# A change to a kernel

A Trainium2 kernel in raw Bass. Each change is traced through the code before it is run; then its result is given, and at the end why.

## The inputs

From the reference program:

~~~python
kernel_name = 'mk_macaron_d4_jaxref_r8_e5b5d1'
~~~

The reference program's inputs, by name, type and shape:

~~~text
L0_attn_hidden_states: float32 [1, 1024, 256]
L0_attn_Wq: float32 [128, 256]
L0_attn_Wk: float32 [32, 256]
L0_attn_Wv: float32 [32, 256]
L0_attn_Wo: float32 [256, 128]
L0_attn_v_emb0: float32 [128]
L0_attn_v_emb1: float32 [128]
L0_attn_tau: float32 []
L0_ffn_wq_gate: int32 [704, 256]
L0_ffn_s_gate: float32 [704]
L0_ffn_wq_up: int32 [704, 256]
L0_ffn_s_up: float32 [704]
L0_ffn_wq_down: int32 [256, 704]
L0_ffn_s_down: float32 [256]
L1_attn_A_log: float32 [256, 16]
L1_attn_x_proj_w: float32 [32, 256]
L1_attn_x_proj_b: float32 [32]
L1_attn_dt_proj_w: float32 [256, 256]
L1_attn_dt_proj_b: float32 [256]
L1_attn_out_proj_w: float32 [256, 256]
L1_attn_out_proj_b: float32 [256]
L1_ffn_w_router: float32 [256, 16]
L1_ffn_we1: float32 [16, 256, 128]
L1_ffn_we3: float32 [16, 256, 128]
L1_ffn_we2: float32 [16, 128, 256]
L1_ffn_ws1: float32 [256, 512]
L1_ffn_ws3: float32 [256, 512]
L1_ffn_ws2: float32 [512, 256]
L2_attn_Wq: float32 [192, 256]
L2_attn_Wk: float32 [192, 256]
L2_attn_Wv: float32 [384, 256]
L2_attn_Wb: float32 [6, 256]
L2_attn_Wa: float32 [6, 256]
L2_attn_A_log: float32 [6]
L2_attn_dt_bias: float32 [6]
L2_attn_conv_wq: float32 [192, 4]
L2_attn_conv_wk: float32 [192, 4]
L2_attn_conv_wv: float32 [384, 4]
L2_attn_Wg: float32 [384, 256]
L2_attn_norm_w: float32 [64]
L2_attn_Wo: float32 [256, 384]
L2_ffn_ln_w: float32 [256]
L2_ffn_ff_ln_w: float32 [256]
L2_ffn_wq: float32 [256, 2048]
L2_ffn_wk: float32 [256, 512]
L2_ffn_wv: float32 [256, 512]
L2_ffn_wo: float32 [2048, 256]
L2_ffn_wg: float32 [256, 16]
L2_ffn_w1: float32 [16, 256, 256]
L2_ffn_w3: float32 [16, 256, 256]
L2_ffn_w2: float32 [16, 256, 256]
L3_attn_A_l: float32 [32, 32]
L3_attn_r_l: float32 [1]
L3_attn_B_l: float32 [32, 32]
L3_attn_C_l: float32 [32, 32]
L3_ffn_Wr: float32 [256, 8]
L3_ffn_Wg: float32 [8, 256, 256]
L3_ffn_Wu: float32 [8, 256, 256]
L3_ffn_Wd: float32 [8, 256, 256]
~~~

## The kernel

This version passes the check below. Parts that the changes do not touch are left out, as marked.

~~~python
from contextlib import ExitStack
import concourse.bass as bass
import numpy as np
from concourse import mybir
F32 = mybir.dt.float32
F32R = mybir.dt.float32r
BF16 = mybir.dt.bfloat16
I32 = mybir.dt.int32
ALU = mybir.AluOpType
ACT = mybir.ActivationFunctionType
AX = mybir.AxisListType
P = 128
T = 1024
D = 256
NT = T // P
KD = D // P
HALF = 512
# ... lines 18 to 45 left out
    def sb(self, name, shape, dt=F32):
        return self.stack.enter_context(self.nc.sbuf_tensor(name + self.tag, shape, dt))
    def ps(self, name, shape):
        return self.stack.enter_context(self.nc.psum_tensor(name + self.tag, shape, F32))
    def sem(self, name):
        s = self.nc.alloc_semaphore(name + self.tag)
        self.sems.append(s)
        return s
# ... lines 54 to 91 left out
class Norm:
    def __init__(self, s, core, kind, weight=None):
# ... lines 94 to 96 left out
        self.rows = s.sb("rows", [P, NT, D]) if kind == "both" else core.xn
# ... lines 98 to 107 left out
        if weight is not None:
            self.wcol = s.sb("wcol", [P, KD])
            self.w_loaded = s.sem("norm_weight_loaded")
    def load(self, sp):
        if self.weight is not None:
            sp.dma_start(self.wcol[:], self.core.dram[self.weight]).then_inc(self.w_loaded, 16)
    def tiles(self, half):
        return slice(half * 4, half * 4 + 4)
    def dve(self, dve):
# ... lines 117 to 129 left out
        for half in range(NH):
# ... lines 131 to 140 left out
            for t in range(half * 4, half * 4 + 4, 2):
# ... lines 142 to 144 left out
                else:
                    r = int(self.kind == "both")
# ... lines 147 to 149 left out
    def act(self, act, between=lambda: None):
# ... lines 151 to 164 left out
        for half in range(NH):
            act.wait_ge(self.shift_ready, half + 1)
            for t in range(half * 4 + 1, half * 4 + 4, 2):
                r = int(self.kind == "both")
# ... lines 169 to 192 left out
def layernorm(core, kind="plain", weight=None):
# ... lines 194 to 197 left out
    with s.block() as block:
# ... lines 199 to 202 left out
        def _(dve):
            norm.dve(dve)
            for half in range(NH):
                dve.wait_ge(norm.turned, half + 1)
                if weight is None:
# ... lines 208 to 214 left out
        def _(act):
            norm.act(act)
            if weight is not None:
                act.wait_ge(norm.w_loaded, 16)
            for half in range(NH):
                act.wait_ge(norm.turned, half + 1)
                nc.scalar.activation(xnT[:, 0, half * HALF:(half + 1) * HALF], psT[:, half, 0, :], ACT.Copy,
                                     scale=norm.wcol[:, 0:1] if weight is not None else 1.0)
        if kind == "both":
# ... lines 224 to 230 left out
class Router:
    def __init__(self, s, core, name, experts, top, gain, rest=0, rest_gain=0.0):
# ... lines 233 to 247 left out
        (self.loaded, self.rounded, self.split, self.lgT_ps, self.lgT_sb, self.logits, self.rel, self.exps, self.gates, self.gT_ps, self.gT_sb,
# ... lines 249 to 263 left out
    def round_weights(self, act):
        act.wait_ge(self.loaded, 16)
        self.nc.scalar.activation(self.w[0][:], self.wr[:], ACT.Copy).then_inc(self.rounded, 1)
    def split_weights(self, dve):
        if self.rest:
            self.nc.vector.memset(self.restrow[:], self.rest_gain).then_inc(self.rest_set, 1)
        dve.wait_ge(self.rounded, 1)
# ... lines 271 to 332 left out
def norm_ffn(core, weights, chunks, gates_per_pair, routing=None, kind="plain", norm_weight=None):
# ... lines 334 to 339 left out
    W = 3 * D
# ... lines 341 to 375 left out
    def cols(half):
        return slice(half * HALF, (half + 1) * HALF)
    with s.block() as block:
# ... lines 379 to 429 left out
        def _(pe):
# ... lines 431 to 434 left out
            def up(i, u, first):
# ... lines 436 to 444 left out
                for g in range(2):
                    for n, (wp, xp, k) in enumerate(terms):
                        last = nc.tensor.matmul(psU[:, u % 2, g, :], wp[:, j, g * D + k * P:g * D + (k + 1) * P],
                                                xp[:, k, cols(half)], start=n == 0, stop=n == len(terms) - 1)
# ... lines 449 to 487 left out
        def _(act):
# ... lines 489 to 509 left out
            if norm_weight is not None:
                act.wait_ge(norm.w_loaded, 16)
            for half in range(NH):
                act.wait_ge(norm.turned, half + 1)
                for k in range(KD):
                    nc.scalar.activation(xr[0][:, k, cols(half)], psU[:, half, k, :], ACT.Copy,
                                         scale=norm.wcol[:, k:k + 1] if norm_weight is not None else 1.0).then_inc(x_round, 1)
# ... lines 517 to 551 left out
        def _(dve):
# ... lines 553 to 555 left out
            for half in range(NH):
                for k in range(KD):
                    dve.wait_ge(x_round, 2 * half + k + 1)
                    first_part = xr[0][:, k, cols(half)].bitcast(F32)
                    if norm_weight is None:
                        done = nc.vector.tensor_tensor(xr[1][:, k, cols(half)], psU[:, half, k, :], first_part, ALU.subtract)
                    else:
                        done = nc.vector.scalar_tensor_tensor(xr[1][:, k, cols(half)], psU[:, half, k, :],
# ... lines 564 to 582 left out
            def weigh(i, u, first):
# ... lines 584 to 589 left out
                nc.vector.tensor_tensor(hid[:, u % 2, :], prod[:, u, :], gate[:, j, cols(half)],
# ... lines 591 to 620 left out
def l3_attention(core):
# ... lines 622 to 628 left out
    att = s.sb("att", [P, KD, D])
# ... lines 630 to 632 left out
    psS = s.ps("psS", [P, KD, D])
# ... lines 634 to 639 left out
    with s.block() as block:
# ... lines 641 to 645 left out
        def _(pe):
# ... lines 647 to 651 left out
            for k in range(KD):
                last = nc.tensor.matmul(psS[:, k, :], uw[:, 0, k * P:(k + 1) * P], uw[:, 1, :], start=True,
# ... lines 654 to 664 left out
        def _(act):
# ... lines 666 to 668 left out
            nc.scalar.activation(att[:], psS[:], ACT.Relu).then_inc(relus, 1)
# ... lines 670 to 688 left out
def l1_scan(core):
# ... lines 690 to 725 left out
    with s.block() as block:
# ... lines 727 to 776 left out
        def _(act):
# ... lines 778 to 783 left out
            for c in range(KD):
                for half in range(NH):
                    act.wait_ge(dt_ps, 2 * c + half + 1)
                    to = slice(half * HALF, (half + 1) * HALF)
# ... lines 788 to 847 left out
                dve.wait_ge(dbx_done, u + 1)
                dve.wait_ge(da_done, u + 1)
                if u >= 2:
                    dve.wait_ge(hc_done, u - 1)
                nc.vector.tensor_tensor_scan(hs[:, c, :], whole(psP[:, c, :, :]), dbx[:, c, :], 0.0, ALU.mult,
                                             ALU.add).then_inc(scan_done, 1)
            dve.wait_ge(biased, 1)
            xb = x[:, :, :].rearrange("p (b t) d -> p b (t d)", b=4)
            for b in range(4):
                dve.wait_ge(out_ps, b + 1)
                nc.vector.tensor_tensor(xb[:, b, :], psP[:, b // 2, b % 2, :], xb[:, b, :], ALU.add)
    s.close()
class GroupAttention:
    UNITS = 4 * NT
    ORDER = (4, 3, 5, 2, 6, 1, 7, 0)
    PLACES = 10
    def __init__(self, s, nc, ident, dv, mask, hooks):
        self.nc, self.ident, self.dv, self.mask, self.hooks = nc, ident, dv, mask, hooks
        self.q = s.sb("q_parts", [P, 4, T], F32R)
        self.k = [s.sb(f"k_part{m}", [P, T], F32R) for m in range(2)]
        self.k0 = [s.sb(f"first_keys_part{m}", [P, 2 * P], F32R) for m in range(2)]
        self.v = s.sb("v_parts", [P, NT, P], F32R)
        self.p = s.sb("probs", [P, 4, T])
        self.pT = [s.sb(f"probsT_part{m}", [P, self.PLACES, 4, P], F32R) for m in range(2)]
        self.shift = s.sb("o_second", [dv, HALF])
        self.negmax = s.sb("neg_max", [P, self.UNITS])
        self.rowsum = s.sb("row_sum", [P, self.UNITS])
        self.rinv = s.sb("row_inverse", [P, self.UNITS])
        self.ident16 = s.sb("ident_bf16", [P, P], BF16)
        self.mask16 = s.sb("mask_bf16", [P, P], BF16)
        self.psS = s.ps("psS", [P, 2, 2, HALF])
        self.psT = s.ps("psT", [P, 2, HALF])
        self.psO = s.ps("psO", [P, HALF])
        (self.const16, self.scored, self.maxed, self.exped, self.inverted, self.scaled, self.valued, self.shifted,
         self.kept) = (s.sem(n) for n in (
             "bf16_constants", "scores_done", "max_done", "exp_done", "inverse_done", "probs_scaled", "pv_done",
             "o_second_done", "o_done_plus_one"))
        self.turned = [s.sem(f"transposed{b}") for b in range(2)]
        self.first = [s.sem(f"first_part{b}") for b in range(2)]
        self.emptied = [s.sem(f"second_part{b}") for b in range(2)]
        self.listed = []
        chunk = 0
        for n in range(self.UNITS):
            k = -(-self.blocks(n) // 4)
            self.listed.append(list(range(chunk, chunk + k)))
            chunk += k
        self.per_group, self.per_bank = chunk, chunk // 2
        assert chunk % 2 == 0
    def tile(self, n):
        return self.ORDER[n // 4 % NT]
    def blocks(self, n):
        return self.tile(n) + 1
    def chunks(self, n):
        return [c + self.per_group * (n // self.UNITS) for c in self.listed[n % self.UNITS]]
    def place(self, quad):
        return 0 if quad % 2 else self.PLACES - self.blocks(4 * quad)
    def constants(self, dve):
        nc = self.nc
        nc.vector.tensor_copy(self.ident16[:], self.ident[:])
        nc.vector.tensor_copy(self.mask16[:], self.mask[:]).then_inc(self.const16, 1)
        dve.sem_inc(self.kept, 1)
    def run(self, engine, groups, start, step):
        start()
        for s in range(-6, 0):
            step(0, s, False)
        with engine.Fori(0, groups - 1) as g:
            for s in range(self.UNITS):
                step(g, s, False)
        for s in range(self.UNITS):
            step(groups - 1, s, True)
    def exists(self, n, last):
        return 0 <= n and not (last and n >= self.UNITS)
    def pe(self, pe, groups):
        nc = self.nc
        def scores(g, n, last):
            if not self.exists(n, last):
                return
            self.hooks.before_scores(pe, g, n)
            if n >= 2:
                pe.wait_ge(self.exped, self.UNITS * g + n - 1)
# ... lines 928 to 933 stand in the diff
                nc.tensor.matmul(out[:, 0:w], queries, keys[0][:, b * HALF:b * HALF + w], start=True, stop=False)
# ... lines 935 to 942 stand in the diff
                return
            pe.wait_ge(self.scaled, self.UNITS * g + n + 1)
            for j, c in enumerate(self.chunks(n)):
                if c >= 2:
                    pe.wait_ge(self.emptied[c % 2], self.per_bank * g + c // 2)
                for b in range(4 * j, min(self.blocks(n), 4 * j + 4)):
                    done = nc.tensor.transpose(self.psT[:, c % 2, (b % 4) * P:(b % 4 + 1) * P],
                                               self.p[:, n % 4, b * P:(b + 1) * P], self.ident[:])
                done.then_inc(self.turned[c % 2], 1)
        def values(g, s):
            quad, r = s // 4, s % 4
            if s < 0 or r == 3:
                return
            blocks = self.blocks(s)
            lo, hi = r * blocks // 3, (r + 1) * blocks // 3
            if lo == 0 and hi > 0:
                done = self.chunks(4 * quad + 3)[-1]
                for c in (done - 1, done):
                    pe.wait_ge(self.emptied[c % 2], self.per_bank * g + c // 2 + 1)
                pe.wait_ge(self.kept, NT * g + quad + 1)
            for i in range(lo, hi):
                b = blocks - 1 - i
                self.hooks.before_values(pe, g, quad, b)
                for m in range(2):
                    last = nc.tensor.matmul(
                        self.psO[:], self.v[:, b, :],
                        self.pT[m][:, self.place(quad) + b, :, :].rearrange("p h w -> p (h w)"),
                        start=i == 0 and m == 0, stop=i == blocks - 1 and m == 1)
            if r == 2:
                last.then_inc(self.valued, 1)
        def start():
            scores(0, 0, False)
            scores(0, 1, False)
        def step(g, s, last):
            scores(g, s + 8, last)
            turn(g, s + 4, last)
            values(g, s)
            self.hooks.pe_step(pe, g, s, last)
        self.run(pe, groups, start, step)
    def act(self, act, groups):
        nc = self.nc
        def exp(g, n, last):
            if not self.exists(n, last):
                return
            act.wait_ge(self.maxed, self.UNITS * g + n + 1)
            if n >= 4:
                c = self.chunks(n - 4)[-1]
                act.wait_ge(self.turned[c % 2], self.per_bank * g + c // 2 + 1)
            w, at = self.blocks(n) * P, n % self.UNITS
            scores = self.psS[:, n % 2, :, :].rearrange("p b w -> p (b w)")
            nc.scalar.activation(self.p[:, n % 4, 0:w], scores[:, 0:w], ACT.Exp, bias=self.negmax[:, at:at + 1],
                                 accum_out=self.rowsum[:, at:at + 1]).then_inc(self.exped, 1)
        def step(g, s, last):
            if s % 4 == 3 and s > 0:
                act.wait_ge(self.valued, NT * g + s // 4 + 1)
                act.wait_ge(self.kept, NT * g + s // 4 + 1)
                nc.scalar.activation(self.shift[:], self.psO[64:64 + self.dv, :], ACT.Copy).then_inc(self.shifted, 1)
            exp(g, s + 7, last)
            n = s + 4
            if self.exists(n, last):
                for j, c in enumerate(self.chunks(n)):
                    act.wait_ge(self.turned[c % 2], self.per_bank * g + c // 2 + 1)
                    if n >= 8:
                        act.wait_ge(self.valued, NT * g + n // 4 - 1)
                    out, in_ = self.piece(0, n, j, c)
                    nc.scalar.activation(out, in_, ACT.Copy).then_inc(self.first[c % 2], 1)
            self.hooks.act_step(act, g, s, last)
        self.run(act, groups, lambda: exp(0, 0, False), step)
    def piece(self, m, n, j, c):
        b, e = 4 * j, min(self.blocks(n), 4 * j + 4)
        at = self.place(n // 4)
        return (self.pT[m][:, at + b:at + e, n % 4, :],
                self.psT[:, c % 2, 0:(e - b) * P].rearrange("p (b w) -> p b w", w=P))
    def pool(self, pool, groups):
        def step(g, s, last):
            n = s + 6
            if self.exists(n, last):
                pool.wait_ge(self.inverted, self.UNITS * g + n + 1)
                w, at = self.blocks(n) * P, n % self.UNITS
                self.nc.gpsimd.tensor_tensor(self.p[:, n % 4, 0:w], self.p[:, n % 4, 0:w],
                                             self.rinv[:, at:at + 1].to_broadcast([P, w]),
                                             ALU.mult).then_inc(self.scaled, 1)
            self.hooks.pool_step(pool, g, s, last)
        self.run(pool, groups, lambda: None, step)
    def dve(self, dve, groups):
        nc = self.nc
        def maximum(g, n, last):
            if not self.exists(n, last):
                return
            dve.wait_ge(self.scored, self.UNITS * g + n + 1)
            scores, at = self.psS[:, n % 2, :, :].rearrange("p b w -> p (b w)"), n % self.UNITS
            nc.vector.tensor_reduce(self.negmax[:, at:at + 1], scores[:, 0:self.blocks(n) * P], AX.X, ALU.max,
                                    negate=True).then_inc(self.maxed, 1)
        def start():
            maximum(0, 0, False)
            maximum(0, 1, False)
        def step(g, s, last):
            n = s + 6
            if self.exists(n, last):
                dve.wait_ge(self.exped, self.UNITS * g + n + 1)
                at = n % self.UNITS
                nc.vector.reciprocal(self.rinv[:, at:at + 1], self.rowsum[:, at:at + 1]).then_inc(self.inverted, 1)
            maximum(g, s + 8, last)
            if s % 4 == 3 and s > 0:
                dve.wait_ge(self.shifted, NT * g + s // 4 + 1)
                for half in range(2):
                    pick = lambda ap: ap.rearrange("p (k h w) -> p k h w", h=2, w=P)[:, :, half, :]
                    done = self.hooks.keep(dve, g, self.tile(s), half, pick(self.psO[0:self.dv, :]),
                                           pick(self.shift[:]))
                done.then_inc(self.kept, 1)
            n = s + 4
            if self.exists(n, last):
                for j, c in enumerate(self.chunks(n)):
                    dve.wait_ge(self.first[c % 2], self.per_bank * g + c // 2 + 1)
                    out, in_ = self.piece(1, n, j, c)
                    first, _ = self.piece(0, n, j, c)
                    nc.vector.tensor_tensor(out, in_, first.bitcast(F32), ALU.subtract).then_inc(
                        self.emptied[c % 2], 1)
# ... lines 1061 to 1066 stand in the diff
        pass
    def pe_step(self, pe, g, s, last):
        pass
    def act_step(self, act, g, s, last):
        pass
    def pool_step(self, pool, g, s, last):
        pass
    def dve_step(self, dve, g, s, last):
        pass
class Splits(Hooks):
    PIECES = ((None, 1), (None, 0), (0, 1), (1, 1), (0, 0), (1, 0))
    FIRST_KEYS = len(PIECES)
    ROUND_AT = {20: (0, 1), 21: (2,), 22: (3,), 24: (4,), 25: (5,), 26: (FIRST_KEYS,)}
    SPLIT_AT = {21: 0, 22: 2, 23: 3, 25: 4, 26: 5, 27: FIRST_KEYS}
    def setup(self, s, nc, att, v_all, dv):
        self.nc, self.att, self.v_all, self.dv = nc, att, v_all, dv
        self.rounded, self.split, self.part_split, self.k_split, self.v_round, self.v_split = (s.sem(n) for n in (
            "pieces_rounded", "pieces_split", "even_head_split", "first_keys_split", "v_rounded", "v_split"))
    def before_scores(self, pe, g, n):
        to, n = g + n // 32, n % 32
        if n == 0:
            pe.wait_ge(self.k_split, to + 1)
        if n in (0, 2, 4, 6):
            pe.wait_ge(self.split, 6 * to + 2 + n // 2)
        if n == 28:
            pe.wait_ge(self.split, 6 * to + 6)
    def before_values(self, pe, g, quad, b):
        if quad == 0 and b == self.att.blocks(0) - 1:
            pe.wait_ge(self.v_split, 2 * g + 1)
        if quad == 0 and b == 0:
            pe.wait_ge(self.v_split, 2 * g + 2)
    def split_order(self, i):
        return max(i, 1)
    def pool_split(self, pool, to, i, before):
        pool.wait_ge(self.rounded, 7 * to + i + 1)
        if i == self.FIRST_KEYS:
            pool.wait_ge(self.k_split, to + 1)
        before()
        self.split_piece(pool, to, i).then_inc(self.split, 1)
        pool.wait_ge(self.split, 6 * to + self.split_order(i))
    def round_values(self, to, blocks):
        self.nc.gpsimd.tensor_copy(self.att.v[:, blocks, 0:self.dv],
                                   self.v_all[:, blocks, bass.ds(to * self.dv, self.dv)]).then_inc(self.v_round, 1)
    def split_values(self, dve, to, part, blocks):
        dve.wait_ge(self.v_round, 2 * to + part + 1)
        self.nc.vector.tensor_tensor(self.att.v[:, blocks, 64:64 + self.dv],
                                     self.v_all[:, blocks, bass.ds(to * self.dv, self.dv)],
                                     self.att.v[:, blocks, 0:self.dv].bitcast(F32),
                                     ALU.subtract).then_inc(self.v_split, 1)
    def split_first_keys(self, dve, to):
        dve.wait_ge(self.rounded, 7 * to + 2)
        self.split_piece(dve, to, 1).then_inc(self.k_split, 1)
    def act_start(self, act):
        self.whole_ready(act, 0)
        for i in range(self.FIRST_KEYS + 1):
            self.round_piece(0, i).then_inc(self.rounded, 1)
    def pool_start(self, pool):
        self.round_values(0, slice(1, NT))
        self.round_values(0, slice(0, 1))
        for i in (0, 2, 3, 4, 5, self.FIRST_KEYS):
            self.pool_split(pool, 0, i, lambda: pool.wait_ge(self.v_round, 2))
    def dve_start(self, dve):
        self.split_values(dve, 0, 0, slice(1, NT))
        self.split_values(dve, 0, 1, slice(0, 1))
        self.split_first_keys(dve, 0)
    def act_step(self, act, g, s, last):
        if last or s not in self.ROUND_AT:
            return
        for i in self.ROUND_AT[s]:
            if i == 0:
                self.whole_ready(act, g + 1)
            act.wait_ge(self.att.scored, 32 * g + (28 if i < 4 else 32))
            self.round_piece(g + 1, i).then_inc(self.rounded, 1)
    def pool_step(self, pool, g, s, last):
        if last:
            return
        if s in self.SPLIT_AT:
            self.pool_split(pool, g + 1, self.SPLIT_AT[s], lambda: pool.wait_ge(self.att.scaled, 32 * g + s + 7))
        if s == 28:
            pool.wait_ge(self.att.valued, NT * g + 7)
            self.round_values(g + 1, slice(1, NT))
        if s == 31:
            pool.wait_ge(self.att.valued, NT * g + 8)
            self.round_values(g + 1, slice(0, 1))
    def dve_step(self, dve, g, s, last):
        if last:
            return
        if s == 21:
            self.split_first_keys(dve, g + 1)
        if s == 29:
            self.split_values(dve, g + 1, 0, slice(1, NT))
        if s == 31:
            self.split_values(dve, g + 1, 1, slice(0, 1))
class L2Hooks(Splits):
    PROJECT = (1, 3, 5, 7, 10, 13)
    OUTPUT = (4, 8, 12, 16, 20, 24, 28, 31)
    JOBS = sorted([(s, "project", u) for u, s in enumerate(PROJECT)] + [(s, "output", q) for q, s in enumerate(OUTPUT)])
    UNITS = len(PROJECT)
    SWAPPED_AT = {s + 2: u for u, s in enumerate(PROJECT)}
    ADD_AT = {s + 3: u for u, s in enumerate(PROJECT)}
    def __init__(self, core, s):
        nc = core.nc
        self.core, self.hT, self.acc = core, core.xnT, core.acc
# ... lines 1170 to 1175 stand in the diff
        self.swap = s.sb("qk_swapped", [P, 2, HALF])
        self.whole = s.sb("qk_whole", [P, 6, HALF])
        self.share = s.ps("share", [P, HALF])
        (self.wp_loaded, self.wo_loaded, self.share_ps, self.share_read, self.raw_done, self.rotated,
         self.whole_done) = (s.sem(n) for n in (
             "w_group_loaded", "w_o_loaded", "share_psum", "share_read", "raw_copied", "rotated", "qk_whole_done"))
        self.swap_loaded = [s.sem(f"swap_loaded{i}") for i in range(2)]
    def jobs_before(self, g, s, last):
        jobs = [j for j in self.JOBS if not last or j[1] == "output"]
        return self.UNITS + len(self.JOBS) * g + sum(j[0] < s for j in jobs)
    def job(self, s, last):
        for at, kind, j in self.JOBS:
# ... lines 1188 to 1193 stand in the diff
    def slot(self, u):
        which, half = self.unit(u)
        return 2 * which + half
    def project(self, u, out):
        which, half = self.unit(u)
        at, step = (KD * D, P) if which == 0 else ((which - 1) * P, D)
        for k in range(KD):
            w = at + k * step
            done = self.nc.tensor.matmul(out, self.wp[:, w:w + P], self.hT[:, k, half * HALF:(half + 1) * HALF],
                                         start=k == 0, stop=k == KD - 1)
        done.then_inc(self.share_ps, 1)
    def table(self, u, r):
        half = self.unit(u)[1]
        return self.rope[:, r, half * HALF:(half + 1) * HALF]
    def multiply(self, out, in_, u, r):
        if self.unit(u)[0] == 0:
            return self.nc.vector.tensor_tensor(out, in_, self.table(u, r), ALU.mult)
        return self.nc.vector.scalar_tensor_tensor(out, in_, 0.125, self.table(u, r), ALU.mult, ALU.mult)
    def rotate(self, dve, to, u, bank):
        if u >= 2 or not isinstance(to, int):
            dve.wait_ge(self.whole_done, self.UNITS * to + u - 1)
        dve.wait_ge(self.raw_done, self.UNITS * to + u + 1)
        self.multiply(self.rot[:, u % 2, 0, :], bank, u, 0).then_inc(self.share_read, 1)
    def rotate_swapped(self, dve, to, u):
        dve.wait_ge(self.swap_loaded[u % 2], 64 * (self.UNITS // 2 * to + u // 2 + 1))
        self.multiply(self.rot[:, u % 2, 1, :], self.swap[:, u % 2, :], u, 1).then_inc(self.rotated, 1)
    def copy_raw(self, act, to, u, bank):
        if u >= 2 or not isinstance(to, int):
            act.wait_ge(self.rotated, self.UNITS * to + u - 1)
        self.nc.scalar.activation(self.raw[:, u % 2, :], bank, ACT.Copy).then_inc(self.raw_done, 1)
    def swap_halves(self, sp, to, u):
        sp.wait_ge(self.raw_done, self.UNITS * to + u + 1)
        for b in range(4):
            rows, other = slice(32 * b, 32 * b + 32), slice(32 * (b ^ 1), 32 * (b ^ 1) + 32)
            sp.dma_start(self.swap[rows, u % 2, :], self.raw[other, u % 2, :]).then_inc(self.swap_loaded[u % 2], 16)
    def add(self, pool, to, u):
        pool.wait_ge(self.rotated, self.UNITS * to + u + 1)
        self.nc.gpsimd.tensor_tensor(self.whole[:, self.slot(u), :], self.rot[:, u % 2, 0, :], self.rot[:, u % 2, 1, :],
                                     ALU.add).then_inc(self.whole_done, 1)
    def whole_ready(self, act, to):
        act.wait_ge(self.whole_done, 6 * to + 6)
    def key_parts(self, i):
        if i == self.FIRST_KEYS:
            return self.att.k0[0][:], self.att.k0[1][:], self.whole[:, 0, 0:2 * P]
        half = self.PIECES[i][1]
        cols = slice(half * HALF, (half + 1) * HALF)
        return self.att.k[0][:, cols], self.att.k[1][:, cols], self.whole[:, half, :]
    def is_keys(self, i):
        return i == self.FIRST_KEYS or self.PIECES[i][0] is None
    def round_piece(self, to, i):
        if self.is_keys(i):
            first, _, whole = self.key_parts(i)
            return self.nc.scalar.activation(first, whole, ACT.Copy)
        pair, half = self.PIECES[i]
        cols = slice(half * HALF, (half + 1) * HALF)
        for m in range(2):
            rows = slice(64 * m, 64 * m + 64)
            done = self.nc.scalar.activation(self.att.q[rows, 2 * pair + m, cols],
                                             self.whole[rows, 2 + 2 * pair + half, :], ACT.Copy)
        return done
    def split_piece(self, engine, to, i):
        if self.is_keys(i):
            first, second, whole = self.key_parts(i)
            e = self.nc.vector if i == 1 else self.nc.gpsimd
            return e.tensor_tensor(second, whole, first.bitcast(F32), ALU.subtract)
        pair, half = self.PIECES[i]
        cols = slice(half * HALF, (half + 1) * HALF)
        for m in range(2):
            rows, other = slice(64 * m, 64 * m + 64), slice(64 - 64 * m, 128 - 64 * m)
            if m:
                engine.wait_ge(self.part_split, 4 * to + 2 * (1 - half) + pair + 1)
            done = self.nc.gpsimd.tensor_tensor(self.att.q[other, 2 * pair + m, cols],
                                                self.whole[rows, 2 + 2 * pair + half, :],
                                                self.att.q[rows, 2 * pair + m, cols].bitcast(F32), ALU.subtract)
            if m == 0:
                done.then_inc(self.part_split, 1)
        return done
    def keep(self, dve, g, tile, half, first, second):
        if half == 0:
            q = GroupAttention.ORDER.index(tile)
# ... lines 1274 to 1287 left out
    def pe_step(self, pe, g, s, last):
        if -6 <= s < -1:
            self.project_values(pe, s + 9)
        if s == -1:
            pe.wait_ge(self.v_sb, NT)
        kind, j = self.job(s, last)
        if kind is None or s < 0:
            return
        pe.wait_ge(self.share_read, self.jobs_before(g, s, last))
        if kind == "project":
            if j == 0:
                pe.wait_ge(self.wp_loaded, 16 * g + 32)
            self.project(j, self.share[:])
            return
        if j == 0:
            pe.wait_ge(self.wo_loaded, 16 * g + 16)
        pe.wait_ge(self.att.kept, NT * g + j + 2)
        for k in range(KD):
            done = self.nc.tensor.matmul(self.share[:, 0:D], self.oT[:, k, :], self.wo[:, k, :], start=k == 0,
                                         stop=k == KD - 1)
        done.then_inc(self.share_ps, 1)
    def act_step(self, act, g, s, last):
        super().act_step(act, g, s, last)
        if -6 <= s < -1:
            self.copy_values(act, s + 9)
        kind, u = self.job(s, last)
        if kind == "project" and s >= 0:
            act.wait_ge(self.share_ps, self.jobs_before(g, s, last) + 1)
            self.copy_raw(act, g + 1, u, self.share[:])
    def pool_step(self, pool, g, s, last):
        if s in self.ADD_AT and not last:
            self.add(pool, g + 1, self.ADD_AT[s])
        super().pool_step(pool, g, s, last)
        if s == -2:
            pool.wait_ge(self.v_sb, NT)
            self.round_values(0, slice(1, NT))
            self.round_values(0, slice(0, 1))
    def dve_step(self, dve, g, s, last):
        super().dve_step(dve, g, s, last)
        self.last = last
        if s == -1:
            self.split_values(dve, 0, 0, slice(1, NT))
            self.split_values(dve, 0, 1, slice(0, 1))
        if s in self.SWAPPED_AT and not last:
            self.rotate_swapped(dve, g + 1, self.SWAPPED_AT[s])
        kind, j = self.job(s, last)
        if kind is None or s < 0:
            return
        if kind == "project":
            self.rotate(dve, g + 1, j, self.share[:])
            return
        dve.wait_ge(self.share_ps, self.jobs_before(g, s, last) + 1)
        t = GroupAttention.ORDER[j]
        self.nc.vector.tensor_tensor(self.acc[:, t, :], self.share[:, 0:D], self.acc[:, t, :],
                                     ALU.add).then_inc(self.share_read, 1)
def l2_attention(core):
    nc, s = core.nc, Stage(core)
    x, hT, acc, ident = core.x, core.xnT, core.acc, core.ident
    G, DV = 8, 64
    norm = Norm(s, core, "both", "l2_ln_w")
    att_mask = s.sb("causal_mask", [P, P])
    hooks = L2Hooks(core, s)
    att = GroupAttention(s, nc, ident, DV, att_mask, hooks)
    wv = s.sb("w_v", [P, KD, G * DV])
    v_all = s.sb("v_all", [P, NT, G * DV])
    hooks.setup(s, nc, att, v_all, DV)
    psS = att.psS
    mask_loaded, rope_loaded, wv_loaded, v_ps, v_sb = (s.sem(n) for n in (
        "mask_loaded", "rope_loaded", "w_v_loaded", "v_psum", "v_sbuf"))
    even_ready, odd_ready = s.sem("hT_even_ready"), s.sem("hT_odd_ready")
    hooks.late_banks, hooks.wv, hooks.v_ps, hooks.v_sb = (hooks.share[:], att.psO[:]), wv, v_ps, v_sb
    unit_banks = [psS[:, u // 2, u % 2, :] for u in range(4)] + list(hooks.late_banks)
    with s.block() as block:
        @block.sync
        def _(sp):
            def load(to, tile, name, sem):
                sp.dma_start(tile[:], core.dram[name][to]).then_inc(sem, 16)
            norm.load(sp)
            load(0, hooks.wp, "l2_wgroup", hooks.wp_loaded)
            sp.dma_start(hooks.rope[:], core.dram["l2_rope"]).then_inc(rope_loaded, 16)
            sp.dma_start(att_mask[:], core.dram["l2_mask"]).then_inc(mask_loaded, 16)
            sp.dma_start(wv[:], core.dram["l2_wv"]).then_inc(wv_loaded, 16)
            load(0, hooks.wo, "l2_wo", hooks.wo_loaded)
# ... lines 1371 to 1384 stand in the diff
        def _(pool):
            norm.pool(pool)
            for u in range(3):
                hooks.add(pool, 0, u)
            hooks.pool_split(pool, 0, 0, lambda: None)
            hooks.add(pool, 0, 3)
            hooks.pool_split(pool, 0, 2, lambda: pool.wait_ge(hooks.whole_done, 4))
            for u in (4, 5):
                hooks.add(pool, 0, u)
            for i in (3, 4, 5, hooks.FIRST_KEYS):
                hooks.pool_split(pool, 0, i, lambda: pool.wait_ge(hooks.whole_done, 6))
            att.pool(pool, G)
        @block.tensor
        def _(pe):
            norm.pe(pe, lambda half, k: psS[:, half, k, :])
            pe.wait_ge(hooks.wp_loaded, 16)
            for u in range(hooks.UNITS):
                if u == 0:
                    pe.wait_ge(even_ready, NH)
                    pe.wait_ge(odd_ready, NH)
                hooks.project(u, unit_banks[u])
            pe.wait_ge(wv_loaded, 16)
            for t in range(3):
                hooks.project_values(pe, t)
            pe.wait_ge(att.const16, 1)
            att.pe(pe, G)
        @block.scalar
        def _(act):
            def raw(u):
                act.wait_ge(hooks.share_ps, u + 1)
                hooks.copy_raw(act, 0, u, unit_banks[u])
            def round_piece(i):
                act.wait_ge(hooks.whole_done, min(i, hooks.UNITS - 1) + 1)
                hooks.round_piece(0, i).then_inc(hooks.rounded, 1)
            norm.act(act)
            act.wait_ge(norm.w_loaded, 16)
            for half in range(NH):
                act.wait_ge(norm.turned, half + 1)
                nc.scalar.activation(hT[:, 0, half * HALF:(half + 1) * HALF], psS[:, half, 0, :], ACT.Copy,
                                     scale=norm.wcol[:, 0:1]).then_inc(even_ready, 1)
            for u in range(4):
                raw(u)
            round_piece(0)
            raw(4)
            round_piece(1)
            raw(5)
            round_piece(2)
            for t in range(3):
                hooks.copy_values(act, t)
                round_piece(3 + t)
            round_piece(hooks.FIRST_KEYS)
            att.act(act, G)
        @block.vector
        def _(dve):
            norm.dve(dve)
            dve.wait_ge(norm.w_loaded, 16)
            for half in range(NH):
                dve.wait_ge(norm.turned, half + 1)
                nc.vector.tensor_scalar(hT[:, 1, half * HALF:(half + 1) * HALF], psS[:, half, 1, :],
                                        norm.wcol[:, 1:2], None, ALU.mult).then_inc(odd_ready, 1)
            dve.wait_ge(mask_loaded, 16)
            att.constants(dve)
            dve.wait_ge(rope_loaded, 16)
            for u in range(hooks.UNITS):
                hooks.rotate(dve, 0, u, unit_banks[u])
                if u:
                    hooks.rotate_swapped(dve, 0, u - 1)
            hooks.split_first_keys(dve, 0)
            hooks.rotate_swapped(dve, 0, hooks.UNITS - 1)
            att.dve(dve, G)
            dve.wait_ge(hooks.share_read, hooks.jobs_before(G - 1, T, True))
            nc.vector.scalar_tensor_tensor(x[:].rearrange("p t d -> p (t d)"), acc[:].rearrange("p t d -> p (t d)"),
                                           0.5, x[:].rearrange("p t d -> p (t d)"), ALU.mult, ALU.add)
    s.close()
class L0Hooks(Splits):
    def __init__(self, core, s, rows):
        self.qs = s.sb("q_whole", [P, 4, T])
        self.ks = s.sb("k_whole", [P, T])
        self.oG = s.sb("o_group", [rows, 4, T])
        self.q_loaded = [s.sem(f"q_loaded{i}") for i in range(8)]
        self.k_loaded = [s.sem(f"k_loaded{i}") for i in range(2)]
        self.stored = s.sem("o_stored_plus_one")
    def whole_ready(self, act, to):
        for sem in self.k_loaded + self.q_loaded:
            act.wait_ge(sem, 16 * to + 16)
    def parts(self, i):
# ... lines 1471 to 1473 left out
        cols = slice(half * HALF, (half + 1) * HALF)
        if pair is None:
            return self.att.k[0][:, cols], self.att.k[1][:, cols], self.ks[:, cols]
        heads = slice(2 * pair, 2 * pair + 2)
        return self.att.q[:, heads, cols], self.att.q[64:P, heads, cols], self.qs[:, heads, cols]
# ... lines 1479 to 1481 left out
    def split_piece(self, engine, to, i):
        first, second, whole = self.parts(i)
        if i < self.FIRST_KEYS and self.PIECES[i][0] is not None:
# ... lines 1485 to 1492 left out
def l0_attention(core):
    nc, s = core.nc, Stage(core)
    x, xnT, ident = core.x, core.xnT, core.ident
    G, NB, W, H = 4, 8, 4, 16
    HN = H * NB
    KV = G * NB
    att_mask = s.sb("causal_mask", [P, P])
    F = NB * W
    hooks = L0Hooks(core, s, NB)
    att = GroupAttention(s, nc, ident, NB, att_mask, hooks)
# ... lines 1503 to 1519 left out
    psS = att.psS
# ... lines 1521 to 1536 left out
    with s.block() as block:
        @block.sync
        def _(sp):
# ... lines 1540 to 1555 left out
            for w in range(W):
                late = W - 1 - w
                sp.dma_start(k_rows[w, :, late:T], kT[:, 0:T - late]).then_inc(k_stored[w], 16)
            sp.wait_ge(q_scaled, 1)
            for w in range(W):
                late = W - 1 - w
                sp.dma_start(q_rows[w, :, late:T], qT[:, 0:T - late]).then_inc(q_stored[w], 16)
# ... lines 1563 to 1581 left out
            with sp.Fori(0, G - 1) as g:
# ... lines 1583 to 1587 left out
            store(G - 1)
            sp.wait_ge(stored, 16 * G + 16)
            sp.dma_start(oT[:], core.o_rows.rearrange("h p t -> (h p) t")).then_inc(oT_loaded, 16)
        @block.gpsimd
        def _(pool):
# ... lines 1593 to 1600 left out
            att.pool(pool, G)
        @block.tensor
        def _(pe):
            pe.wait_ge(ld["l0_wk"], 16)
            for half in range(NH):
                for k in range(KD):
                    last = nc.tensor.matmul(psS[0:KV, 0, half, :], wk[:, k, :],
# ... lines 1608 to 1610 left out
            for half in range(NH):
                for k in range(KD):
                    last = nc.tensor.matmul(psS[:, 1, half, :], wq[:, k, :],
# ... lines 1614 to 1625 left out
            att.pe(pe, G)
            pe.wait_ge(mixed, 4)
            pe.wait_ge(ld["l0_wo"], 16)
            for b in range(4):
                for t in (2 * b, 2 * b + 1):
                    last = nc.tensor.matmul(psS[:, b // 2, b % 2, (t % 2) * D:(t % 2 + 1) * D],
# ... lines 1632 to 1634 left out
        def _(act):
            act.wait_ge(itau_ready, 1)
            for half in range(NH):
                act.wait_ge(k_ps, half + 1)
                nc.scalar.activation(kT[:, half * HALF:(half + 1) * HALF], psS[0:KV, 0, half, :], ACT.Tanh,
                                     scale=itau[0:KV, 0:1]).then_inc(k_tanh, 1)
            for half in range(NH):
                act.wait_ge(q_ps, half + 1)
                nc.scalar.activation(qT[:, half * HALF:(half + 1) * HALF], psS[:, 1, half, :], ACT.Tanh,
# ... lines 1644 to 1655 left out
            att.act(act, G)
        @block.vector
        def _(dve):
# ... lines 1659 to 1669 left out
            att.dve(dve, G)
# ... lines 1671 to 1681 left out
            for b in range(4):
                dve.wait_ge(out_ps, b + 1)
                nc.vector.tensor_tensor(xb[:, b, :], psS[:, b // 2, b % 2, :], xb[:, b, :], ALU.add)
    s.close()
class Delta:
    H, DK, DV = 6, 32, 64
# ... lines 1688 to 1691 left out
    def __init__(self, core):
        self.memory = s = Stage(core)
        H = self.H
# ... lines 1695 to 1702 left out
def l2_delta_inputs(core, d):
    nc, s = core.nc, Stage(core)
    xnT, ident = core.xnT, core.ident
    H, DK, CT = d.H, d.DK, d.CT
# ... lines 1707 to 1875 left out
def l2_delta_chunks(core, d):
    nc, s = core.nc, Stage(core)
    ident = core.ident
    H, DK, DV, QK = d.H, d.DK, d.DV, d.QK
# ... lines 1880 to 1918 left out
    with s.block() as block:
# ... lines 1920 to 1956 left out
        def _(pe):
            with pe.Fori(0, NT // 2) as i:
# ... lines 1959 to 1980 left out
                for b in range(B):
                    pe.wait_ge(d_exp, B * i + b + 1)
                    for j, (e, h) in enumerate(systems(b)):
                        to = slice(j * P, (j + 1) * P)
# ... lines 1985 to 1993 left out
                for k in range(LEVELS):
# ... lines 1995 to 2004 left out
                    for b in range(B):
                        pe.wait_ge(b_sb, B * LEVELS * i + B * k + b + 1)
                        for j in range(4):
                            to = slice(j * P, (j + 1) * P)
# ... lines 2009 to 2014 left out
                for e in range(2):
# ... lines 2016 to 2031 left out
                    for h in range(H):
                        b, j = place(e, h)
                        to = slice(h * DV, (h + 1) * DV)
# ... lines 2035 to 2132 left out
def l2_delta_output(core, d):
    nc, s = core.nc, Stage(core)
    x, xnT, ident = core.x, core.xnT, core.ident
    H, DV, V = d.H, d.DV, d.V
# ... lines 2137 to 2224 left out
        def sb(name, shape):
            return stack.enter_context(nc.sbuf_tensor(name, shape, F32))
# ... lines 2227 to 2279 left out
def layouts(a):
# ... lines 2281 to 2307 left out
    cols = lambda w: by_partition(w).transpose(1, 0, 2)
    groups = []
    for g in range(8):
        wq, wk = a["L2_ffn_wq"][:, g * D:(g + 1) * D], a["L2_ffn_wk"][:, g * 64:(g + 1) * 64]
        wk = np.concatenate([wk, wk], axis=1)
        groups.append(np.concatenate([c for w in (wq, wk) for c in cols(w)], axis=1))
# ... lines 2314 to 2357 left out
~~~

## The check

Each version is built for the chip and then run in the instruction-level simulator with its race detector on. The run must end, and the outputs must be finite and agree with the reference within bounds. A version can fail by a data race, a semaphore race, a deadlock, NaN or inf, wrong values, a read of memory that it has not written, or a refusal by the build. The simulator fills memory that was never written with NaN and refuses most reads of bytes that still belong to an earlier tile. The race detector takes semaphore waits and drains, with what follows from them, as order. Queue order serves between TensorE's matmuls and transposes, except in the row-tile case below; on another engine it does not order a compute instruction's write after an earlier compute instruction's read, whatever the distance. It also counts as data races, when nothing orders them, two engines on one PSUM bank and 32-partition quadrant, reads included; two matmuls from different row tiles of one tiling mode into one bank and quadrant; and two Pool instructions in which different Q7 cores both read or both write the same 16 partitions, the cores being counted from each operand's start partition. A wait on an engine's compute instruction covers its earlier compute instructions. Most reads of SBUF or PSUM bytes last written under another tensor's name are refused, padding included.

## Change 1, to the kernel above

~~~diff
--- before.py
+++ after.py
@@ -928,6 +928,7 @@
             qt, head = self.tile(n), n % 4
             queries = self.q[:, head, qt * P:(qt + 1) * P]
             keys = self.k0 if qt == 0 else self.k
+            both = self.hooks.both_halves(head, qt) if qt >= 4 else None
             for b in range(qt // 4 + 1):
                 out = self.psS[:, n % 2, b, :]
                 w = min(max((qt + 1) * P - b * HALF, 2 * P), HALF)
@@ -935,8 +936,14 @@
                 if b == qt // 4:
                     diagonal = out[:, qt % 4 * P:(qt % 4 + 1) * P]
                     nc.tensor.matmul(diagonal, self.ident16[:], self.mask16[:], start=False, stop=False)
-                done = nc.tensor.matmul(out[:, 0:w], queries, keys[1][:, b * HALF:b * HALF + w],
-                                        start=False, stop=True)
+                if both is None:
+                    done = nc.tensor.matmul(out[:, 0:w], queries, keys[1][:, b * HALF:b * HALF + w],
+                                            start=False, stop=True)
+            if both is not None:
+                for b in range(2):
+                    w = min(max((qt + 1) * P - b * HALF, 2 * P), HALF)
+                    done = nc.tensor.matmul(self.psS[:, n % 2, b, 0:w], both[b],
+                                            keys[1][64 * b:64 * b + 64, b * HALF:b * HALF + w], start=False, stop=True)
             done.then_inc(self.scored, 1)
         def turn(g, n, last):
             if not self.exists(n, last):
@@ -1061,6 +1068,8 @@
             self.hooks.dve_step(dve, g, s, last)
         self.run(dve, groups, start, step)
 class Hooks:
+    def both_halves(self, head, qt):
+        return None
     def before_scores(self, pe, g, n):
         pass
     def before_values(self, pe, g, quad, b):
@@ -1170,6 +1179,8 @@
         self.rope = s.sb("rope", [P, 2, T])
         self.wp = s.sb("w_group", [P, KD * (D + P)])
         self.wo = s.sb("w_o_group", [P, KD, D])
+        self.again = s.sb("late_queries_again", [P, 2, HALF], F32R)
+        self.again_loaded = s.sem("late_queries_again_loaded")
         self.oT = s.sb("oT", [P, KD, P])
         self.rot = s.sb("rotated", [P, 2, 2, HALF])
         self.raw = s.sb("qk_raw", [P, 2, HALF])
@@ -1188,6 +1199,24 @@
             if at == s and not (last and kind == "project"):
                 return kind, j
         return None, None
+    def both_halves(self, head, qt):
+        cols = slice(qt * P, (qt + 1) * P)
+        late = slice(qt * P - HALF, (qt + 1) * P - HALF)
+        own = slice(64 * (head % 2), 64 * (head % 2) + 64)
+        other = slice(64 - own.start, 128 - own.start)
+        halves = [self.att.q[own, head, cols], self.again[other, head // 2, late]]
+        return halves[::-1] if head % 2 else halves
+    def repeat_queries(self, sp, to):
+        sp.wait_ge(self.rounded, 7 * to + 4)
+        for head in range(4):
+            own = slice(64 * (head % 2), 64 * (head % 2) + 64)
+            other = slice(64 - own.start, 128 - own.start)
+            sp.dma_start(self.again[other, head // 2, :].bitcast(F32),
+                         self.att.q[own, head, HALF:T].bitcast(F32)).then_inc(self.again_loaded, 16)
+    def before_scores(self, pe, g, n):
+        super().before_scores(pe, g, n)
+        if n % 32 == 0:
+            pe.wait_ge(self.again_loaded, 64 * (g + n // 32) + 64)
     def unit(self, u):
         pair, half = self.PIECES[u]
         return 0 if pair is None else pair + 1, half
@@ -1371,14 +1400,17 @@
             for u in range(hooks.UNITS):
                 hooks.swap_halves(sp, 0, u)
             load(1, hooks.wp, "l2_wgroup", hooks.wp_loaded)
+            hooks.repeat_queries(sp, 0)
             with sp.Fori(0, G - 2) as g:
                 for u in range(hooks.UNITS):
                     hooks.swap_halves(sp, g + 1, u)
                 load(g + 2, hooks.wp, "l2_wgroup", hooks.wp_loaded)
+                hooks.repeat_queries(sp, g + 1)
                 sp.wait_ge(hooks.share_ps, hooks.jobs_before(g + 1, 0, False))
                 load(g + 1, hooks.wo, "l2_wo", hooks.wo_loaded)
             for u in range(hooks.UNITS):
                 hooks.swap_halves(sp, G - 1, u)
+            hooks.repeat_queries(sp, G - 1)
             sp.wait_ge(hooks.share_ps, hooks.jobs_before(G - 1, 0, True))
             load(G - 1, hooks.wo, "l2_wo", hooks.wo_loaded)
         @block.gpsimd
~~~

### Trace

1. Hunks in order.
- `pe.scores`: `both` is asked for when `qt >= 4`. The `keys[1]` matmul is skipped in the b loop, and two 64-row matmuls into psS banks (n%2, 0) and (n%2, 1) follow.
- `Hooks.both_halves` returns None by default.
- `L2Hooks.__init__`: new `again` [128, 2, 512] F32R (4 KiB per partition) and semaphore `again_loaded`.
- New `both_halves`, `repeat_queries` (four DMAs, q to `again`) and `before_scores` in L2Hooks.
- Sync block: `repeat_queries` for group 0, for g+1 in the loop, and for G-1.

2. Which units take the new path? ORDER is (4,3,5,2,6,1,7,0), so tiles 4, 5, 6, 7 are units 0-3, 8-11, 16-19 and 24-27. L0Hooks extends Splits, which extends Hooks, so stage L0 gets None and keeps its old matmuls.

3. Operand placement. Head 0: own = 0:64, other = 64:128, so halves are [q[0:64], again[64:128]]. Head 1: own = 64:128, other = 0:64, and the reversed list is [again[0:64], q[64:128]]. Thus `both[b]` always starts at partition 64*b, as `keys[1][64 * b:64 * b + 64, ...]` does. Stationary is 64x128 and moving 64xw, both F32R, with output at partition 0. The row position comes from the operands' start partition, 0 or 64, which is legal.

4. Are the values still right? `round_piece` puts first parts of head 2*pair+m on rows 64m..64m+63, and `split_piece` puts the remainder on the other 64 rows. Key weights are `np.concatenate([wk, wk], axis=1)`, so both row halves of the keys hold the same 64 features. The old pair gave (q1+q2)k1 + (q1+q2)k2. The new one gives (q1+q2)k1 + q1·k2, using either the original or the copied q1. Only the product of two remainders is lost, a second-order term. That closes as a precision matter far below ordinary rounding concerns.

5. Shapes. qt=4: b=0 has w = 512; b=1 has w = max(128, 256) = 256, the same as in the first loop. qt=7: w = 512 in both. `late` for qt=4 is 0:128 and for qt=7 is 384:512, inside `again`. The key columns for b=1 begin at 512.

6. Accumulation. For qt=5 bank 0 gets its start=True matmul; bank 1 gets its start=True matmul and the mask. Then each gets one stop=True matmul. The groups open together lie in different banks, so one start does not clear the other's bits; the Trainium skill's PSUM page gives the cleared region as one bank by the written quadrants. All outputs span 128 partitions.

7. Do two row tiles meet in one bank? Row tile 0 writes only `psS[:, n % 2, 0]`, row tile 64 only `psS[:, n % 2, 1]`. Unit n+2 returns to the same banks with the same assignment. The neighbours into these banks are 128-row matmuls, another tiling mode; the collision rule concerns row tiles of one mode. No pair of equal mode and different row tile shares a bank and quadrant.

8. Does `done.then_inc(self.scored, 1)` cover the bank-0 matmul? It sits on b=1's matmul. The Trainium skill's tensor engine page states matmuls complete in program order even when tiles overlap, and the check counts earlier instructions of the engine as covered. DVE's reduce is therefore ordered after both.

9. Who writes `again`, and is all of it written? Heads 0 and 2 write again[64:128, 0] and again[64:128, 1]; heads 1 and 3 write again[0:64, 0] and again[0:64, 1]. All columns 0:512 are filled, under the tensor's own name. The DMA bitcasts both sides to F32, so there is no cast on the sync queue. The bytes copied were already rounded by ScalarE's F32R output. Whether the builder tracks the rounded state through a DMA is not stated by the Trainium skill.

10. DMA source. `sp.wait_ge(self.rounded, 7 * to + 4)`: ScalarE rounds pieces in the order 0..6. Pieces 2 = (0,1) and 3 = (1,1) are the late halves of both pairs, so the fourth increment means all four heads' columns 512:1024 are ready. The increment sits on the m=1 activation and covers m=0. Pool's remainder writes go to the opposite 64 rows, so they touch no byte that the DMA reads.

11. Reads of `again`. Unit 0: PE waits for 64*0+64 = 64, four DMAs of 16. Unit 32 at g=0 (s=24) waits for 128; unit 32 at g=6 waits for 512. In the last round n >= 32 returns before the hook. The waits are on the complete totals.

12. Can the next batch's increments meet an earlier wait? Batch to+1 is issued after rounded reaches 7*(to+1)+4, which follows ScalarE's `act.wait_ge(self.att.scored, 32 * g + 28)`. That follows PE's wait at unit 0 of that group. No semaphore race arises.

13. Overwriting `again` while PE reads it? The last reader in group g is unit 27. Scored 32g+28 means unit 27 is done. Piece 3 of g+1 is rounded only after that, and SP waits for this rounding before its DMAs. Ordered through semaphores.

14. Overwriting q while the DMA reads it? Pieces 2 and 3 of group g+1 wait for scored 32g+28; these units ran after PE saw `again_loaded` 64*g+64. So the DMA finished before ScalarE writes.

15. Deadlock. At s=24 PE stalls for group g+1's copies. They need ScalarE's step 22: exp 29 (scored in PE step 21), turned for unit 26 (PE step 22), scored 28 (PE step 19) and `whole_done` (Pool add at s=16). All precede PE step 24. SP has by then issued swaps for g+1 (projections end at s=13) and the wp load. The wo load, which follows the copy, waits for all jobs of group g, later anyway.

16. Start of the stage. SP does swaps 0..5, load 1, then waits for rounded 4. ScalarE reaches round_piece(3) after `copy_values(act, 0)`; PE issues `project_values` 0..2 before `att.pe`, thus before its first wait on `again_loaded`. No printed ring closes. The value-copy body is left out.

17. Loop ends. `Fori(0, G - 2)` runs g = 0..5, so copies are made for 0, then 1..6, then 7: eight batches, 512 in total, equal to PE's last wait. In the tail SP waits for rounded 53, from ScalarE in group 6.

18. Space. Growth is 4 KiB. Printed attention and hook tensors plus shared rows come to roughly 196 KiB of about 208; Norm scratch and core allocations are partly left out, so the total cannot be formed exactly.

19. Weighing. No access found is unordered, and values agree to second order. The riskiest new access is the DMA's overwrite of `again` under group g's late score matmuls, closed by `act.wait_ge(self.att.scored, 32 * g + (28 if i < 4 else 32))` followed by SP's wait on `rounded`. Residual doubt lies with SBUF space and the F32R copy through a DMA at build. The forecast is a pass.

Verdict before the run: it passes the check (chance of passing: 73 in 100).

### Result

The version passed the check. It also gave the right result on a Trainium2 chip.

## Why change 1 passed

A near version deadlocked:

~~~text
DeadlockException: Deadlock detected!
simulate(): machine quiescent with 7 timeline(s) still parked — deadlock:
  Core 0: PE waits for SP, SP waits for PE.
  The program has branches, so an instruction said to be still to come may never run.
  Core 0: PE is stuck at I-9262 (RegisterAlu, just before kernel.py:935): late_queries_again_loaded_10 (Sem230) is 64 and must be >= 128. SP I-8126 (DMACopy, kernel.py:1214) would add 16, but comes 3 instructions after I-23030, where SP is stuck; 7 more instructions would add to it.
[cut]
~~~

From that version to this one:

~~~diff
--- before.py
+++ after.py
@@ -1406,12 +1406,12 @@
                     hooks.swap_halves(sp, g + 1, u)
                 load(g + 2, hooks.wp, "l2_wgroup", hooks.wp_loaded)
+                hooks.repeat_queries(sp, g + 1)
                 sp.wait_ge(hooks.share_ps, hooks.jobs_before(g + 1, 0, False))
                 load(g + 1, hooks.wo, "l2_wo", hooks.wo_loaded)
-                hooks.repeat_queries(sp, g + 1)
             for u in range(hooks.UNITS):
                 hooks.swap_halves(sp, G - 1, u)
+            hooks.repeat_queries(sp, G - 1)
             sp.wait_ge(hooks.share_ps, hooks.jobs_before(G - 1, 0, True))
             load(G - 1, hooks.wo, "l2_wo", hooks.wo_loaded)
-            hooks.repeat_queries(sp, G - 1)
         @block.gpsimd
         def _(pool):
~~~

The easiest place to break is where PE waits for the copied queries. In group g, PE runs unit 32 at s=24 and its `before_scores` waits for `64 * (g + n // 32) + 64`, which is 128 at g=0. At that point PE has issued 6 + 11 = 17 share jobs: six initial projections, six in this group, and outputs at s=4, 8, 12, 16 and 20. The outputs at 24, 28 and 31 come later, because `step` calls `scores` before `pe_step`.

SP's `sp.wait_ge(hooks.share_ps, hooks.jobs_before(g + 1, 0, False))` needs 6 + 14 = 20 at g=0. In this version `hooks.repeat_queries(sp, g + 1)` stands before that wait and needs only `rounded`, which ScalarE supplies at s=22 from units up to 27. No ring closes.

The near version put the copy after the wait. SP then needed PE's last three outputs, while PE needed SP's copies. The message matches: `late_queries_again_loaded_10` is 64 and must be 128, and the DMA that would add to it comes 3 instructions after SP's stuck I-23030. That I-23030 is the `share_ps` wait is likely, as the message does not name it. The deciding rule is from the code and the message: each queue runs in order, so a wait blocks the copies behind it.

The trace in hindsight. The forecast was right. Step 15 decided it: it placed the copy before the wo load's wait and saw that this wait covers all jobs of group g. It did not count the 17 jobs issued against the 20 needed. Step 16 rested on the left-out value-copy body, and step 18's 196 KiB on allocations partly left out. The pass settles that the version fits and that the build accepts an F32R copy through the DMA; the chip run gave the right result, so the dropped product of remainders in step 4 does no visible harm there.

To carry over. When a change adds a DMA that a compute engine waits for, check each earlier wait on the issuing queue: count whether the increments it needs come before or after the compute engine's own new wait.
